# A change to a kernel

A Trainium2 kernel in raw Bass. Each change is traced through the code before it is run; then its result is given, and at the end why.

## The inputs

From the reference program:

~~~python
kernel_name = 'mk_perceiver_d2_seqx_r2_d7f2dc'
~~~

The reference program's inputs, by name, type and shape:

~~~text
x: float32 [1, 512, 512]
ctx_1024: float32 [1, 8192, 512]
mask_S2_ik0: int32 [8192]
L0_xattn_qkv_w: float32 [1536, 512]
L0_xattn_proj_w: float32 [512, 512]
L0_xattn_proj_b: float32 [512]
L0_attn_sin: float32 [2048, 32]
L0_attn_cos: float32 [2048, 32]
L0_attn_decay: float32 [16, 2, 1]
L0_attn_Wq: float32 [512, 512]
L0_attn_Wv: float32 [512, 512]
L0_attn_Wo: float32 [512, 512]
L0_attn_Wg: float32 [512, 512]
L0_attn_ln_g: float32 [512]
L0_attn_ln_b: float32 [512]
L0_ffn_w_gate: float32 [1536, 512]
L0_ffn_w_up: float32 [1536, 512]
L0_ffn_w_down: float32 [512, 1536]
L1_xattn_Wq: float32 [512, 512]
L1_xattn_Wkv: float32 [64, 512]
L1_xattn_Wc: float32 [512, 512]
L1_attn_W_in: float32 [2320, 512]
L1_attn_conv_w: float32 [1280, 4]
L1_attn_conv_b: float32 [1280]
L1_attn_dt_bias: float32 [16]
L1_attn_A_log: float32 [16]
L1_attn_D: float32 [16]
L1_attn_norm_w: float32 [1024]
L1_attn_W_out: float32 [512, 1024]
L1_ffn_w1: float32 [2048, 512]
L1_ffn_conv_w: float32 [2048, 1, 3]
L1_ffn_conv_b: float32 [2048]
L1_ffn_w2: float32 [512, 2048]
~~~

## The kernel

This version passes the check below. Parts that the changes do not touch are left out, as marked.

~~~python
from contextlib import ExitStack
import concourse.bass as bass
from concourse import mybir
F32 = mybir.dt.float32
F16 = mybir.dt.float16
BF16 = mybir.dt.bfloat16
I32 = mybir.dt.int32
U32 = mybir.dt.uint32
ALU = mybir.AluOpType
ACT = mybir.ActivationFunctionType
AX = mybir.AxisListType
RMAX = bass.bass_isa.ReduceOp.max
RADD = bass.bass_isa.ReduceOp.add
P = 128
D = 512
DT = D // P
N = 512
NT = N // P
M = 8192
MT = M // P
CH = 4
NCH = MT // CH
PAIRS = NCH // 2
EPS = 1e-5
ROUND = 12582912.0
FF0 = 1536
F0T = FF0 // P
QB = 32
ATT_H = 16
DH = D // ATT_H
SSM_H = 16
SSM_P = 64
SSM_I = SSM_H * SSM_P
SSM_N = 128
CONV = SSM_I + 2 * SSM_N
CVT = CONV // P
IT = SSM_I // P
PROJ = 2 * SSM_I + 2 * SSM_N + SSM_H
FF1 = 2048
F1T = FF1 // P
QP = PROJ // 4
W_UP = 64.0
NEG = -1e30
Q_SCALE = float(D // 8) ** -0.5
def layout(v, np):
    def arr(name):
        return np.asarray(v[name])
    def blocks32(w):
        o, i = w.shape
        return w.reshape(o // QB, QB, i // P, P // QB, QB).transpose(3, 1, 2, 0, 4).reshape(P, (i // P) * o)
    def columns(x):
        return x.reshape(-1, P).T
# ... lines 53 to 56 left out
    out = {
# ... lines 58 to 70 left out
        "Wk1T": np.tile(wkv[:DH].T, (1, P // DH)), "Wv1T": np.tile(wkv[DH:].T, (1, P // DH)),
# ... lines 72 to 82 left out
def perceiver_kernel(nc, a, out, stages=6):
    ctx = ExitStack()
    with ctx:
        def sb(name, shape, dt):
            return ctx.enter_context(nc.sbuf_tensor(name, shape, dt))
        def sem(name):
            return ctx.enter_context(nc.semaphore(name))
        X = sb("X", [P, NT, D], F32)
        XN = sb("XN", [P, NT, D], F32)
        XT = sb("XT", [P, DT, N], F32)
        IDENT = sb("IDENT", [P, P], F32)
        ONES = sb("ONES", [P, P], F32)
        MEANW = sb("MEANW", [P, P], F32)
        UPPER = sb("UPPER", [P, P], F32)
        IDENTB = sb("IDENTB", [P, P], BF16)
        FUTUREB = sb("FUTUREB", [P, P], BF16)
        ZROW = sb("ZROW", [1, D], F16)
        MASKI = sb("MASKI", [P, MT], I32)
        MASK = sb("MASK", [P, MT], F32)
        W_RECIP = sb("W_RECIP", [P, 8], F32)
        W_MEAN = sb("W_MEAN", [P, 2], F32)
        MASKC = sb("MASKC", [P, 2, CH], F32)
        EPSC = sb("EPSC", [P, 1], F32)
        STATS = sb("STATS", [P, NT, 6], F32)
        MV = sb("MV", [P, NT, 2], F32)
        STD = sb("STD", [P, NT], F32)
        RSTD = sb("RSTD", [P, NT], F32)
        COLS = sb("COLS", [P, 64], F32)
        SM = sb("SM", [P, 64], F32)
        arena = sb("arena", [P, 178 * 256], F32)
        PS = ctx.enter_context(nc.psum_tensor("PS", [P, 8, 512], F32))
        def view(at, shape, dt=F32):
            size = 2 if dt in (F16, BF16) else 4
            n = 1
            for s in shape:
                n *= s
            v = arena[:, at // 4:(at + n * size) // 4]
            if dt != F32:
                v = v.bitcast(dt)
            if len(shape) == 1:
                return v
            if len(shape) == 2:
                return v.rearrange("p (a b) -> p a b", a=shape[0])
            return v.rearrange("p (a b c) -> p a b c", a=shape[0], b=shape[1])
        K = 1024
        def marks(*names):
            return {name: n + 1 for n, name in enumerate(names)}
        PE_MARK = marks("s0_close", "s0_den", "s1_mean", "s1_var", "s4_dt_psum", "s4_sums", "s5_row_psum", "s5_mag_psum", "s5_scale_psum")
        DVE_MARK = marks("s0_mask", "s1_rstd", "w_scale", "s3_memidx", "s4_dtb", "s4_dta", "s4_sums_read", "s5_xinv", "s5_row", "s5_scale",
                          "s5_out_scale")
        ACT_MARK = marks("s1_std", "s4_softplus", "s4_rms")
        POOL_MARK = marks("s0_primed", "const_ready", "s1_wall", "s3_primed", "s3_iota", "s4_pad", "s5_pad")
# ... lines 135 to 147 left out
        ln_rstd = sem("ln_rstd")
        ln_xn = sem("ln_xn")
        xt_psum = sem("xt_psum")
        xt_ready = sem("xt_ready")
        dve_order = sem("dve_order")
        settled = sem("settled")
        act_order = sem("act_order")
        pool_order = sem("pool_order")
        def settle(eng):
            eng.sem_inc(settled, 1)
        def norm_tile(dve, stage, t):
            n = NT * stage + t + 1
            dve.bn_stats(STATS[:, t, :], X[:, t, :]).then_inc(ln_stats, 1)
            dve.wait_ge(ln_stats, n)
            dve.bn_aggr(MV[:, t, :], STATS[:, t, :]).then_inc(ln_var, 1)
            dve.wait_ge(ln_std, n)
            dve.reciprocal(RSTD[:, t:t + 1], STD[:, t:t + 1]).then_inc(ln_rstd, 1)
            dve.wait_ge(ln_rstd, n)
            return dve.tensor_scalar(XN[:, t, :], X[:, t, :], MV[:, t, 0:1], RSTD[:, t:t + 1],
                                     ALU.subtract, ALU.mult)
        def norm_act(act, stage):
            for t in range(NT):
                act.wait_ge(ln_var, NT * stage + t + 1)
                act.activation(STD[:, t:t + 1], MV[:, t, 1:2], ACT.Sqrt, bias=EPSC[:, 0:1]).then_inc(ln_std, 1)
        def add_tile(dve, stage, t):
            dve.wait_ge(out_psum, NT * stage + t + 1)
            dve.tensor_tensor(X[:, t, :], PS[:, 4 + t, :], X[:, t, :], ALU.add).then_inc(x_done, 1)
            dve.wait_ge(x_done, NT * stage + t + 1)
        def turn_tile(pe, stage, t):
            pe.wait_ge(ln_xn, NT * stage + t + 1)
            for c in range(DT):
                ins = pe.transpose(PS[:, c, t * P:(t + 1) * P], XN[:, t, c * P:(c + 1) * P], IDENT[:, :])
                if t == NT - 1:
                    ins.then_inc(xt_psum, 1)
        def matmul_split(pe, out, weights, moving, c, n):
            (w_hi, w_lo), (m_hi, m_lo) = weights, moving
            pe.matmul(out, w_hi, m_hi, start=(c == 0), stop=False)
            pe.matmul(out, w_hi, m_lo, start=False, stop=False)
            return pe.matmul(out, w_lo, m_hi, start=False, stop=(c == n - 1))
        def transpose_x_act(act, stage):
            for c in range(DT):
                act.wait_ge(xt_psum, DT * stage + c + 1)
                act.copy(XT[:, c, :], PS[:, c, :]).then_inc(xt_ready, 1)
        class Order:
            def __init__(self, eng, s):
                self.eng, self.s, self.n = eng, s, 0
            def add(self, n):
                self.n += n
            def __call__(self, ins):
                self.n += 1
                ins.then_inc(self.s, 1)
                self.eng.wait_ge(self.s, self.n)
            def note(self, ins):
                self.n += 1
                ins.then_inc(self.s, 1)
            def wait(self):
                self.eng.wait_ge(self.s, self.n)
        ST = view(0, [MT, N])
        CR = view(128 * K, [2, CH, 512])
        CHI = view(144 * K, [2, CH, 512], F16)
        CLO = view(152 * K, [2, CH, 512], F16)
        QHI = view(160 * K, [DT, N], F16)
        QLO = view(164 * K, [DT, N], F16)
        PHI = view(160 * K, [CH, N], F16)
        PLO = view(172 * K, [CH, N], F16)
        PSUMS = view(164 * K, [N])
        RUNMAX = view(168 * K, [N])
        COLMAX = view(170 * K, [N])
        WQ = view(0, [DT, D])
        WK = view(8 * K, [DT, D])
        WQK = view(16 * K, [DT, D])
        PROJT = XN
        WVT = XT
        O = view(0, [NT, D])
        Z = view(8 * K, [DT, D])
        BIAS = view(16 * K, [D])
# ... lines 224 to 249 left out
        BANKS = 8
        AHEAD_SPLIT = 2
        AHEAD_TILES = CH + 1
        AHEAD_BANK = BANKS
# ... lines 254 to 480 left out
        RW = view(18 * K, [4, DT, D])
        STATE = view(50 * K, [DT, N])
        SQ = STATE
        Y = view(58 * K, [DT, N])
        GATE = view(66 * K, [DT, N])
        RSTDB = view(74 * K, [N])
        WABS = view(0, [2, 2048])
        LAM, LNG, LNB = SM[:, 0:DT], SM[:, DT:2 * DT], SM[:, 2 * DT:3 * DT]
# ... lines 489 to 496 left out
        def s1_loads(sp):
            for n, name in enumerate(("WvT", "WqT", "WgT", "WoT")):
                sp.dma_start(RW[:, n], a[name].rearrange("(t p) c -> p t c", p=P)).then_inc(w_in[1], 16)
            for dst, name in ((LAM, "lam"), (LNG, "lng"), (LNB, "lnb")):
                sp.dma_start(dst, a[name]).then_inc(w_in[1], 16)
        def s1_pool(pool, link):
            scale_pieces(pool, 0, 10)
            pool.wait_ge(s1_abs, 8)
            pool.partition_all_reduce(COLS[:, 56:64], COLS[:, 48:56], P, RADD).then_inc(pool_marks, 1)
        def s1_act(act, link):
            act.wait_ge(x_done, NT * 1)
            for r in range(2):
                act.dma_start(WABS[:, r, :], a["w12"][r]).then_inc(raw_in[r], 16)
            transpose_x_act(act, 1)
            for e in range(DT):
                for r in (2 * e, 2 * e + 1):
                    act.wait_ge(raw_in[r % 2], 16 * (r // 2 + 1))
                    act.activation(WABS[:, r % 2, :], WABS[:, r % 2, :], ACT.Abs,
                                   accum_out=COLS[:, 48 + r:49 + r]).then_inc(s1_abs, 1)
                add_round(act, 3 + e)
                if e < DT - 1:
                    for r in (2 * e + 2, 2 * e + 3):
                        act.wait_ge(s1_abs, r - 1)
                        act.dma_start(WABS[:, r % 2, :], a["w12"][r]).then_inc(raw_in[r % 2], 16)
                act.wait_ge(s1_proj, 3 * e + 3)
                act.activation(GATE[:, e, :], PS[:, (3 * e + 2) % 8, :], ACT.Silu).then_inc(s1_gate, 1)
            add_round(act, 7)
            for e in range(DT):
                act.wait_ge(s1_cent, e + 1)
                act.activation(SQ[:, e, :], Y[:, e, :], ACT.Square).then_inc(s1_sq, 1)
            act.wait_ge(pe_marks, PE_MARK["s1_var"])
            act.activation(RSTDB, PS[:, 5, :], ACT.Sqrt, bias=EPSC[:, 0:1]).then_inc(act_marks, 1)
            norm_act(act, 2)
        def s1_dve(dve, link):
# ... lines 531 to 543 left out
            for e in range(DT):
                dve.tensor_tensor(Y[:, e, :], Y[:, e, :], PS[:, 4, :], ALU.subtract).then_inc(s1_cent, 1)
            dve.wait_ge(act_marks, ACT_MARK["s1_std"])
            dve.reciprocal(RSTDB, RSTDB).then_inc(dve_marks, 1)
# ... lines 548 to 565 left out
        def s1_pe(pe):
            pe.wait_ge(w_in[1], 7 * 16)
            for e in range(DT):
                for n in range(3):
# ... lines 570 to 572 left out
                    for c in range(DT):
                        if g == 0:
                            pe.wait_ge(xt_ready, DT + c + 1)
                        ins = pe.matmul(PS[:, g % 8, :], RW[:, n, c, e * P:(e + 1) * P], XT[:, c, :],
                                        start=(c == 0), stop=(c == DT - 1))
# ... lines 578 to 593 left out
        UP = view(0, [F0T, N])
        GT = view(24 * K, [F0T, N])
        SG = view(48 * K, [F0T, N])
        PIECE = FF0
        PIECES = 3 * F0T * D // PIECE
        FRAW = view(76 * K, [4, PIECE])
        NBLK = PIECE // QB
        BSC = view(100 * K, [PIECES, NBLK])
        BRC = view(102 * K + 512, [PIECES, NBLK])
        FW = view(106 * K, [3, F0T * D])
        FWP = view(106 * K, [PIECES, PIECE])
        GTW = FW[:, 0].rearrange("p (t o) -> p t o", t=DT)
        UPW = FW[:, 1].rearrange("p (t o) -> p t o", t=DT)
        DNW = FW[:, 2].rearrange("p (t o) -> p t o", t=F0T)
        TILE_MAG = SM[:, 40:64].rearrange("p (a b) -> p a b", a=2)
        SLICES = 3
        PER = F0T // SLICES
        AM = COLS[:, 8:13]
        AR = COLS[:, 16:21]
        SC = COLS[:, 24:29]
        RC = COLS[:, 32:37]
        s2_raw = [sem(f"s2_raw{i}") for i in range(4)]
        s2_brc = sem("s2_brc")
        s2_scaled = sem("s2_scaled")
        s2_rounded = sem("s2_rounded")
        s2_w = sem("s2_w")
        s2_scale = sem("s2_scale")
        s2_mag = sem("s2_mag")
        s2_tmag = sem("s2_tmag")
        s2_all = sem("s2_all")
        s2_up_psum = sem("s2_up_psum")
        s2_up = sem("s2_up")
        s2_gt_psum = sem("s2_gt_psum")
        s2_gt = sem("s2_gt")
# ... lines 628 to 635 left out
        def s2_loads(sp):
            for p in range(PIECES):
                if p >= 4:
                    sp.wait_ge(s2_w, p - 3)
                sp.dma_start(FRAW[:, p % 4, :], a["ffnB"][p]).then_inc(s2_raw[p % 4], 16)
        def requantise(dve, link, p):
            if p < PIECES:
                dve.wait_ge(s2_raw[p % 4], 16 * (p // 4 + 1))
                w = FRAW[:, p % 4, :].rearrange("p (k s) -> p k s", s=QB)
                link(dve.tensor_reduce(BSC[:, p, :], w, AX.X, ALU.max, apply_absolute_value=True))
                link(dve.tensor_scalar(BSC[:, p, :], BSC[:, p, :], 1.0 / 7.0, 1e-12, ALU.mult, ALU.max))
                dve.reciprocal(BRC[:, p, :], BSC[:, p, :]).then_inc(s2_brc, 1)
            if p >= 2:
                p -= 2
                w = FRAW[:, p % 4, :].rearrange("p (k s) -> p k s", s=QB)
                dve.wait_ge(s2_rounded, p + 1)
                link(dve.scalar_tensor_tensor(out=w, in0=w, scalar=ROUND,
                                              in1=BSC[:, p, :].unsqueeze(2).to_broadcast([P, NBLK, QB]),
                                              op0=ALU.subtract, op1=ALU.mult))
                dve.transpose(FWP[:, p, :], FRAW[:, p % 4, :]).then_inc(s2_w, 1)
        def scale_pieces(pool, start, end):
            for p in range(start, end):
                w = FRAW[:, p % 4, :].rearrange("p (k s) -> p k s", s=QB)
                pool.wait_ge(s2_brc, p + 1)
                pool.tensor_tensor(w, w, BRC[:, p, :].unsqueeze(2).to_broadcast([P, NBLK, QB]),
                                   ALU.mult).then_inc(s2_scaled, 1)
        def add_round(act, p):
            act.wait_ge(s2_scaled, p + 1)
            act.activation(FRAW[:, p % 4, :], FRAW[:, p % 4, :], ACT.Copy, bias=ROUND).then_inc(s2_rounded, 1)
        def tiles(v, k):
            return v[:, k * PER:(k + 1) * PER, :]
        def s2_pool(pool, link):
            for n in range(4):
                if n == 1:
                    scale_pieces(pool, 10, PIECES)
                pool.wait_ge(s2_mag, n + 1)
                pool.partition_all_reduce(AR[:, n:n + 1], AM[:, n:n + 1], P, RMAX).then_inc(s2_all, 1)
            pool.wait_ge(s2_scale, 4)
            for k in range(SLICES):
                link(pool.tensor_scalar(tiles(UP, k), tiles(UP, k), RC[:, 3:4], ROUND, ALU.mult, ALU.add))
                pool.tensor_scalar(tiles(UP, k), tiles(UP, k), -ROUND, SC[:, 3:4], ALU.add, ALU.mult).then_inc(s2_up_q, 1)
            pool.wait_ge(s2_mag, 5)
            pool.partition_all_reduce(AR[:, 4:5], AM[:, 4:5], P, RMAX).then_inc(s2_all, 1)
        def take_up(act, start, end):
            for g in range(start, end):
                act.wait_ge(s2_up_psum, g + 1)
                act.copy(UP[:, g, :], PS[:, (F0T + g) % 8, :]).then_inc(s2_up, 1)
        def s2_act(act, link):
            transpose_x_act(act, 2)
            for g in range(F0T):
                act.wait_ge(s2_gt_psum, g + 1)
                act.copy(GT[:, g, :], PS[:, g % 8, :]).then_inc(s2_gt, 1)
                if g % 2 == 0 and g < 8:
                    add_round(act, 8 + g // 2)
            act.wait_ge(s2_scale, 2)
            for k in range(SLICES):
                act.activation(tiles(GT, k), tiles(GT, k), ACT.Copy, scale=RC[:, 1:2], bias=ROUND).then_inc(s2_gt_r, 1)
            take_up(act, 0, 3)
            for k in range(SLICES):
                act.wait_ge(s2_gt_q, k + 1)
                act.activation(tiles(SG, k), tiles(GT, k), ACT.Sigmoid).then_inc(s2_sg, 1)
                take_up(act, 3 + k, 4 + k)
            for k in range(SLICES):
                act.wait_ge(s2_sg, k + 1)
                act.activation(tiles(SG, k), tiles(SG, k), ACT.Copy, scale=65536.0, bias=ROUND).then_inc(s2_sg_r, 1)
                take_up(act, 6 + k, 7 + k)
            take_up(act, 9, F0T)
            act.wait_ge(s2_scale, 3)
            for k in range(SLICES):
                act.activation(tiles(GT, k), tiles(GT, k), ACT.Copy, scale=RC[:, 2:3], bias=ROUND).then_inc(s2_p_r, 1)
            act.wait_ge(s2_scale, 5)
            for k in range(SLICES):
                act.activation(tiles(GT, k), tiles(GT, k), ACT.Copy, scale=RC[:, 4:5], bias=ROUND).then_inc(s2_h_r, 1)
            norm_act(act, 3)
        def s2_dve(dve, link):
            def scale_of(n, last=None):
                dve.wait_ge(s2_all, n + 1)
                if last is not None:
                    link(dve.tensor_scalar(AR[:, n:n + 1], AR[:, n:n + 1], SC[:, last:last + 1], None, ALU.mult))
                link(dve.tensor_scalar(SC[:, n:n + 1], AR[:, n:n + 1], 1.0 / 32767.0, 1e-12, ALU.mult, ALU.max))
                if last is None:
                    dve.reciprocal(RC[:, n:n + 1], SC[:, n:n + 1]).then_inc(s2_scale, 1)
                else:
                    link(dve.reciprocal(RC[:, n:n + 1], SC[:, n:n + 1]))
                    dve.tensor_scalar(RC[:, n:n + 1], RC[:, n:n + 1], SC[:, last:last + 1], None,
                                      ALU.mult).then_inc(s2_scale, 1)
                dve.wait_ge(s2_scale, n + 1)
# ... lines 723 to 725 left out
            link(dve.tensor_scalar(XN[:, :, :], XN[:, :, :], RC[:, 0:1], ROUND, ALU.mult, ALU.add))
            for t in range(NT):
                dve.tensor_scalar(XN[:, t, :], XN[:, t, :], ROUND, SC[:, 0:1], ALU.subtract, ALU.mult).then_inc(ln_xn, 1)
            def tile_magnitude(n, v, g, copied):
                dve.wait_ge(copied, g + 1)
                dve.tensor_reduce(TILE_MAG[:, n, g:g + 1], v[:, g, :], AX.X, ALU.max,
                                  apply_absolute_value=True).then_inc(s2_tmag, 1)
            for g in range(F0T):
                tile_magnitude(0, GT, g, s2_gt)
                if g % 2 and g < 8:
                    requantise(dve, link, 10 + g // 2)
            dve.wait_ge(s2_tmag, NT + F0T)
            dve.tensor_reduce(AM[:, 1:2], TILE_MAG[:, 0, :], AX.X, ALU.max).then_inc(s2_mag, 1)
            scale_of(1)
# ... lines 740 to 745 left out
            for k in range(SLICES):
# ... lines 747 to 752 left out
                if k < 2:
                    for g in range(4 + 2 * k, 6 + 2 * k):
                        tile_magnitude(1, UP, g, s2_up)
            dve.wait_ge(s2_tmag, NT + F0T + 8 + SLICES)
            dve.tensor_reduce(AM[:, 2:3], TILE_MAG[:, 0, 0:SLICES], AX.X, ALU.max).then_inc(s2_mag, 1)
            scale_of(2)
            for g in range(8, F0T):
                tile_magnitude(1, UP, g, s2_up)
            dve.wait_ge(s2_tmag, NT + 2 * F0T + SLICES)
            dve.tensor_reduce(AM[:, 3:4], TILE_MAG[:, 1, :], AX.X, ALU.max).then_inc(s2_mag, 1)
            scale_of(3)
            for k in range(SLICES):
# ... lines 765 to 768 left out
                dve.tensor_reduce(TILE_MAG[:, 1, k:k + 1], tiles(GT, k), AX.XY, ALU.max,
                                  apply_absolute_value=True).then_inc(s2_tmag, 1)
            dve.wait_ge(s2_tmag, NT + 2 * F0T + 2 * SLICES)
            dve.tensor_reduce(AM[:, 4:5], TILE_MAG[:, 1, 0:SLICES], AX.X, ALU.max).then_inc(s2_mag, 1)
            scale_of(4, last=2)
# ... lines 774 to 780 left out
        def s2_pe(pe):
            for t in range(NT):
                turn_tile(pe, 2, t)
            for n, (w, psum) in enumerate(((GTW, s2_gt_psum), (UPW, s2_up_psum))):
                pe.wait_ge(s2_w, 4 * n + 4)
                for g in range(F0T):
                    at = n * F0T + g
                    if at >= 8:
                        if at - 8 < F0T:
                            pe.wait_ge(s2_gt, at - 7)
                        else:
                            pe.wait_ge(s2_up, at - 7 - F0T)
                    for c in range(DT):
                        if at == 0:
                            pe.wait_ge(xt_ready, DT * 2 + c + 1)
                        ins = pe.matmul(PS[:, at % 8, :], w[:, c, g * P:(g + 1) * P], XT[:, c, :],
                                        start=(c == 0), stop=(c == DT - 1))
                    ins.then_inc(psum, 1)
            pe.wait_ge(s2_w, PIECES)
            for g in range(F0T):
                pe.wait_ge(s2_hid, g // PER + 1)
                for t in range(NT):
                    ins = pe.matmul(PS[:, 4 + t, :], GT[:, g, t * P:(t + 1) * P], DNW[:, g, :],
                                    start=(g == 0), stop=(g == F0T - 1))
                    if g == F0T - 1:
                        ins.then_inc(out_psum, 1)
            for t in range(NT):
                turn_tile(pe, 3, t)
# ... lines 809 to 818 left out
        QS = view(146 * K, [DT, N])
        TRAW = view(154 * K, [2048])
        TMID = view(162 * K, [2048])
        TOP8 = view(170 * K, [2, NT, 8])
        IDX8 = view(171 * K, [2, NT, 8], U32)
        TOPV = view(172 * K, [NCH, NT])
        TOPI = view(172 * K + 512, [NCH, NT])
        FROM_END = view(173 * K, [NCH, NT], I32)
        FROM_ENDF = view(173 * K + 512, [NCH, NT])
        BEST = view(174 * K, [NT])
        MEMIDX = view(174 * K + 64, [NT], U32)
        NMAX = view(174 * K + 512, [NT * ATT_H])
        RS3 = view(175 * K, [NT * ATT_H])
        MEM = view(106 * K, [NT, D])
        MEMT = view(114 * K, [DT, N])
        MKT = view(122 * K, [N])
        MVAL = view(124 * K, [NT, DH])
        PB = view(126 * K, [6, N])
        ATTT = view(138 * K, [DT, N])
        PTB = view(154 * K, [2, NT, N])
        WINH = view(0, [4 * DT, QP], F16)
        WINL = view(18 * K + 512, [4 * DT, QP], F16)
        WINRAW = [XN[:, 2 * b:2 * b + 2, :].rearrange("p a b -> p (a b)")[:, 0:QP] for b in range(2)]
        UNITS = NT * ATT_H
        LAG = 4
# ... lines 844 to 875 left out
        def s3_sp(sp):
            sp.wait_ge(s2_w, PIECES)
            sp.dma_start(WQ1, a["Wq1T"].rearrange("(t p) c -> p t c", p=P)).then_inc(w_in[3], 16)
            sp.dma_start(WK1, a["Wk1T"].rearrange("(t p) c -> p t c", p=P)).then_inc(w_in[3], 16)
# ... lines 880 to 943 left out
            def turn(u):
                h, t = u // NT, u % NT
                act.wait_ge(s3_pt_psum, u + 1)
                if h >= 2:
                    act.wait_ge(s3_pv, h - 1)
                act.copy(PTB[:, h % 2, :, t * P:(t + 1) * P],
                         PS[:, 4 + u % 2, :].rearrange("p (m l) -> p m l", m=NT)).then_inc(s3_pt[1], 1)
# ... lines 951 to 1001 left out
            def turn(u):
                h, t = u // NT, u % NT
                dve.wait_ge(s3_pt_psum, u + 1)
                if h >= 2:
                    dve.wait_ge(s3_pv, h - 1)
                dve.tensor_copy(PTB[:, h % 2, :, t * P:(t + 1) * P],
                                PS[:, 4 + u % 2, :].rearrange("p (m l) -> p m l", m=NT)).then_inc(s3_pt[0], 1)
# ... lines 1009 to 1021 left out
        def s3_pe(pe):
            pe.wait_ge(w_in[3], 64)
            for e in range(DT):
                for c in range(DT):
                    if e == 0:
                        pe.wait_ge(xt_ready, DT * 3 + c + 1)
                    ins = pe.matmul(PS[:, 4 + e, :], WQ1[:, c, e * P:(e + 1) * P], XT[:, c, :],
                                    start=(c == 0), stop=(c == DT - 1))
# ... lines 1030 to 1063 left out
            def logits(u):
                h, t = u // NT, u % NT
                rows = slice(DH * (h % 4), DH * (h % 4) + DH)
                if u >= 4:
                    pe.wait_ge(s3_p, u - 3)
                pe.matmul(PS[:, u % 4, :], QS[rows, h // 4, t * P:(t + 1) * P], MKT[rows, :],
                          start=True, stop=True).then_inc(s3_logits, 1)
            def turn(u):
                pe.wait_ge(s3_pn, u + 1)
                if u >= 2:
                    pe.wait_ge(s3_pt[u % 2], u // 2)
                for m in range(NT):
                    ins = pe.transpose(PS[:, 4 + u % 2, m * P:(m + 1) * P], PB[:, u % 6, m * P:(m + 1) * P],
                                       IDENT[:, :])
                ins.then_inc(s3_pt_psum, 1)
            def weigh(h):
                pe.wait_ge(s3_pt[0], 2 * h + 2)
                pe.wait_ge(s3_pt[1], 2 * h + 2)
                if h >= 8:
                    pe.wait_ge(s3_attt, h // 4 - 1)
                for m in range(NT):
                    ins = pe.matmul(PS[DH * (h % 4):DH * (h % 4) + DH, 6 + (h // 4) % 2, :], MVAL[:, m, :],
                                    PTB[:, h % 2, m, :], start=(m == 0), stop=(m == NT - 1))
                ins.then_inc(s3_pv, 1)
# ... lines 1088 to 1102 left out
            turn_tile(pe, 4, NT - 1)
        WIN_HI = view(0, [DT, PROJ], F16)
        WIN_LO = view(18 * K + 512, [DT, PROJ], F16)
        XT_HI = XT[:, 0:2, :].rearrange("p a b -> p (a b)").bitcast(F16).rearrange("p (c n) -> p c n", c=DT)
        XT_LO = XT[:, 2:4, :].rearrange("p a b -> p (a b)").bitcast(F16).rearrange("p (c n) -> p c n", c=DT)
        WOUT = view(37 * K, [IT, D])
        XBC = view(85 * K, [CVT, N + 3])
        CV = view(106 * K, [CVT, N])
        ZG = view(127 * K, [NT, SSM_I])
        YS = view(143 * K, [NT, SSM_I])
        DTX = view(85 * K, [SSM_I + SSM_P])
        WDTX = view(90 * K, [SSM_I])
        DECAY = view(94 * K, [SSM_H, P])
        BNAT = view(163 * K, [P])
        HS = view(102 * K, [SSM_I])
        TMP = view(159 * K, [SSM_I])
        YT = view(106 * K, [IT, N])
        SMALL = 164 * K
        CONVW = view(SMALL, [CVT, 4])
        CONVB = view(SMALL + 256, [CVT])
        DTB = view(SMALL + 512, [SSM_H])
        ALOG = view(SMALL + 768, [SSM_H])
        SSMD = view(SMALL + 1024, [SSM_H])
        NORMW = view(SMALL + 1280, [IT])
        DTV = view(SMALL + 1536, [NT, SSM_H])
        DTA = view(SMALL + 1792, [NT, SSM_H])
        DTVA = view(SMALL + 1536, [2 * NT, SSM_H])
        SUMS = view(SMALL + 3584, [2, NT, SSM_H])
        DTE = view(SMALL + 2048, [NT, SSM_H])
        LA = view(SMALL + 2304, [3, SSM_H])
        ELA = view(SMALL + 2560, [3, SSM_H])
        NLA = view(SMALL + 2816, [SSM_H])
        MS = view(SMALL + 3072, [NT])
        RMS = view(SMALL + 3328, [NT])
        s4_xt_hi = sem("s4_xt_hi")
        s4_conv_psum = sem("s4_conv_psum")
        s4_conv_in = sem("s4_conv_in")
        s4_conv = sem("s4_conv")
# ... lines 1141 to 1153 left out
        s4_state = sem("s4_state")
        s4_hs = sem("s4_hs")
        s4_ys = sem("s4_ys")
        s4_ms = sem("s4_ms")
        s4_yn = sem("s4_yn")
        s4_yt_psum = sem("s4_yt_psum")
        s4_yt = sem("s4_yt")
        def heads(v, n=SSM_H):
            return v.rearrange("p (h c) -> p h c", h=n)
        def s4_loads(sp):
            sp.dma_start(WOUT, a["WoutT"].rearrange("(t p) c -> p t c", p=P)).then_inc(w_in[4], 16)
        def s4_sp(sp):
            sp.wait_ge(x_done, NT * 4)
            for dst, name in ((CONVW, "convw"), (CONVB, "convb"), (NORMW, "normw")):
                sp.dma_start(dst, a[name]).then_inc(small_in, 16)
            for dst, name in ((DTB, "dtb"), (ALOG, "alog"), (SSMD, "ssmd")):
                sp.dma_start(dst, a[name].partition_broadcast(P)).then_inc(small_in, 16)
        def s4_pool(pool, link):
            pool.wait_ge(x_done, NT * 4)
            pool.memset(XBC[:, :, 0:3], 0.0).then_inc(pool_marks, 1)
        def s4_act(act, link):
            for c in range(DT):
                act.wait_ge(xt_psum, DT * 4 + c + 1)
                act.copy(XT_HI[:, c, :], PS[:, c, :]).then_inc(s4_xt_hi, 1)
            act.wait_ge(dve_marks, DVE_MARK["s4_dtb"])
            link(act.activation(DTE, DTV, ACT.Abs))
            link(act.activation(DTE, DTE, ACT.Exp, scale=-1.0))
            act.wait_ge(small_in, 8 * 16)
            link(act.activation(ALOG, ALOG, ACT.Exp))
            act.activation(DTE, DTE, ACT.Ln, bias=1.0).then_inc(act_marks, 1)
            for g in range(CVT + 2):
                if g < CVT:
                    act.wait_ge(s4_conv_psum, g + 1)
                    act.activation(XBC[:, g, 3:], PS[:, g % 4, :], ACT.Copy, scale=1.0 / W_UP).then_inc(s4_conv_in, 1)
                if g >= 2:
                    act.wait_ge(s4_conv, g - 1)
                    act.activation(CV[:, g - 2, :], CV[:, g - 2, :], ACT.Silu).then_inc(s4_cv, 1)
            for g in range(2 * NT):
                act.wait_ge(s4_z_psum, g + 1)
                act.activation(ZG[:, g // 2, (g % 2) * 512:(g % 2 + 1) * 512], PS[:, 4 + g % 2, :],
                               ACT.Silu, scale=1.0 / W_UP).then_inc(s4_z, 1)
            for q in range(NT):
                act.wait_ge(s4_la, q + 1)
                act.activation(ELA, LA, ACT.Exp).then_inc(s4_ela, 1)
                if q:
                    act.wait_ge(s4_intra, q)
                for h in range(SSM_H):
                    act.wait_ge(s4_decay_psum, (SSM_H * q + h) // 4 + 1)
                    ins = act.activation(DECAY[:, h, :], PS[:, 4 + h // 4, (h % 4) * P:(h % 4 + 1) * P], ACT.Exp,
                                         bias=NLA[:, h:h + 1])
                    if h % 4 == 3:
                        ins.then_inc(s4_decay, 1)
            for q in range(NT):
                act.wait_ge(s4_ys, q + 1)
                act.activation(ZG[:, q, :], YS[:, q, :], ACT.Square, accum_out=MS[:, q:q + 1]).then_inc(s4_ms, 1)
                act.wait_ge(s4_ms, q + 1)
            act.activation(RMS, MS, ACT.Sqrt, scale=1.0 / SSM_I, bias=EPSC[:, 0:1]).then_inc(act_marks, 1)
            for c in range(IT):
                act.wait_ge(s4_yt_psum, c + 1)
                if c == 0:
                    act.wait_ge(small_in, 8 * 16)
                act.activation(YT[:, c, :], PS[:, c % 4, :], ACT.Copy, scale=NORMW[:, c:c + 1]).then_inc(s4_yt, 1)
            norm_act(act, 5)
        def s4_dve(dve, link):
            for c in range(DT):
                dve.wait_ge(s4_xt_hi, c + 1)
                dve.tensor_tensor(XT_LO[:, c, :], PS[:, c, :], XT_HI[:, c, :], ALU.subtract).then_inc(xt_ready, 1)
            dve.wait_ge(small_in, 8 * 16)
            dve.wait_ge(pe_marks, PE_MARK["s4_dt_psum"])
            dve.scalar_tensor_tensor(out=DTV, in0=PS[:, 6, :].rearrange("p (t c) -> p t c", t=NT)[:, :, P - SSM_H:],
# ... lines 1224 to 1248 left out
            for q in range(NT):
# ... lines 1250 to 1254 left out
                link(dve.tensor_scalar(NLA, LA[:, 0, :], -1.0, None, ALU.mult))
                dve.tensor_tensor(LA[:, 1, :], LA[:, 2, :], LA[:, 0, :], ALU.subtract).then_inc(s4_la, 1)
                link(dve.tensor_copy(BNAT, PS[:, 2, 0:P]))
                xs = PS[:, 0:2, :].rearrange("p a (h c) -> p (a h) c", c=SSM_P)
# ... lines 1259 to 1278 left out
                dve.wait_ge(s4_z, 2 * q + 2)
                dve.tensor_tensor(YS[:, q, :], YS[:, q, :], ZG[:, q, :], ALU.mult).then_inc(s4_ys, 1)
                dve.wait_ge(s4_hs, q + 1)
                link(dve.tensor_tensor(heads(HS), heads(HS), ELA[:, 2, :].unsqueeze(2).to_broadcast([P, SSM_H, SSM_P]),
# ... lines 1283 to 1287 left out
            for q in range(NT):
                dve.tensor_scalar(YS[:, q, :], YS[:, q, :], RMS[:, q:q + 1], None, ALU.mult).then_inc(s4_yn, 1)
            for t in range(NT):
                add_tile(dve, 4, t)
                quantise_row_tile(dve, link, t)
        def s4_pe(pe):
            pe.wait_ge(s3_win_lo, 4 * DT + 2)
            for t in range(NT):
                cols = slice(t * P, (t + 1) * P)
                for c in range(DT):
                    if t == 0:
                        pe.wait_ge(xt_ready, DT * 4 + c + 1)
                    ins = matmul_split(pe, PS[:, 6, cols], (XT_HI[:, c, cols], XT_LO[:, c, cols]),
                                       (WIN_HI[:, c, PROJ - P:PROJ], WIN_LO[:, c, PROJ - P:PROJ]), c, DT)
# ... lines 1302 to 1326 left out
            for q in range(NT):
# ... lines 1328 to 1333 left out
                pe.transpose(PS[:, 2, 0:P], CV[:, IT, cols], IDENT[:, :])
                pe.matmul(PS[:, 3, 0:P], CV[:, IT, cols], CV[:, IT + 1, cols], start=True, stop=True).then_inc(s4_small, 1)
                if q == 0:
                    pe.wait_ge(dve_marks, DVE_MARK["s4_sums_read"])
# ... lines 1338 to 1379 left out
        XQT = view(85 * K, [DT, N], BF16)
        HT = view(89 * K, [F1T, N + 2])
        CO = view(122 * K, [F1T, N])
        HQ = view(154 * K, [F1T, N], BF16)
        ROWSC = view(170 * K, [N])
        AMX = view(172 * K, [N])
        FCW = view(0, [F1T, 3])
        FCB = view(1 * K, [F1T])
        HABS = view(2 * K, [4, N])
        TAP1 = view(10 * K, [2, N])
        XCL = COLS[:, 0:4]
        XSC = COLS[:, 4:8]
        XINV = COLS[:, 8:12]
        HCL = COLS[:, 12:16]
        HSC = COLS[:, 16:20]
        OSC = COLS[:, 20:24]
        s5_h_psum = sem("s5_h_psum")
        s5_h = sem("s5_h")
        s5_tap0 = sem("s5_tap0")
        s5_tap1 = sem("s5_tap1")
        s5_tap = sem("s5_tap")
        s5_conv = sem("s5_conv")
        s5_silu = sem("s5_silu")
        s5_habs = sem("s5_habs")
        s5_mag = sem("s5_mag")
        s5_scaled = sem("s5_scaled")
        s5_rounded = sem("s5_rounded")
        s5_hq = sem("s5_hq")
        def s5_sp(sp):
            sp.wait_ge(x_done, NT * 5)
            sp.dma_start(FCW, a["fconvw"]).then_inc(w_in[5], 16)
            sp.dma_start(FCB, a["fconvb"]).then_inc(w_in[5], 16)
        def s5_pool(pool, link):
            pool.wait_ge(x_done, NT * 5)
            pool.memset(HT[:, :, 0:1], 0.0)
            pool.memset(HT[:, :, N + 1:N + 2], 0.0).then_inc(pool_marks, 1)
            for g in range(F1T):
                pool.wait_ge(s5_h, g + 1)
                if g >= 2:
                    pool.wait_ge(s5_tap, g - 1)
                pool.tensor_scalar(TAP1[:, g % 2, :], HT[:, g, 1:N + 1], FCW[:, g, 1:2], 1.0,
                                   ALU.mult, ALU.mult).then_inc(s5_tap1, 1)
                pool.wait_ge(s5_tap0, g + 1)
                pool.wait_ge(s5_tap1, g + 1)
                pool.tensor_tensor(CO[:, g, :], CO[:, g, :], TAP1[:, g % 2, :], ALU.add).then_inc(s5_tap, 1)
            for g in range(F1T):
                pool.wait_ge(s5_rounded, g + 1)
                pool.tensor_scalar(HQ[:, g, :], CO[:, g, :], 1.0, -ROUND, ALU.mult, ALU.add).then_inc(s5_hq, 1)
        def s5_act(act, link):
            for c in range(DT):
                act.wait_ge(xt_psum, DT * 5 + c + 1)
                act.copy(XQT[:, c, :], PS[:, c, :]).then_inc(xt_ready, 1)
            act.wait_ge(w_in[5], 32)
            act.wait_ge(pool_marks, POOL_MARK["s5_pad"])
            for g in range(F1T + 2):
# ... lines 1435 to 1438 left out
                if g >= 2:
                    d = g - 2
                    act.wait_ge(s5_conv, d + 1)
                    act.activation(CO[:, d, :], CO[:, d, :], ACT.Silu).then_inc(s5_silu, 1)
                    act.wait_ge(s5_silu, d + 1)
                    if d >= 4:
                        act.wait_ge(s5_mag, d - 2)
                    act.activation(HABS[:, d % 4, :], CO[:, d, :], ACT.Abs).then_inc(s5_habs, 1)
            for g in range(F1T):
                act.wait_ge(s5_scaled, g + 1)
                act.activation(CO[:, g, :], CO[:, g, :], ACT.Copy, bias=ROUND).then_inc(s5_rounded, 1)
        def quantise_row_tile(dve, link, t):
            link(norm_tile(dve, 5, t))
            link(dve.tensor_reduce(XCL[:, t:t + 1], XN[:, t, :], AX.X, ALU.max, apply_absolute_value=True))
            link(dve.tensor_scalar(XCL[:, t:t + 1], XCL[:, t:t + 1], 1e-5, None, ALU.max))
            link(dve.reciprocal(XSC[:, t:t + 1], XCL[:, t:t + 1]))
            link(dve.tensor_scalar(XSC[:, t:t + 1], XSC[:, t:t + 1], 127.0, None, ALU.mult))
            link(dve.tensor_scalar(XN[:, t, :], XN[:, t, :], XSC[:, t:t + 1], ROUND, ALU.mult, ALU.add))
            dve.tensor_scalar(XN[:, t, :], XN[:, t, :], ROUND, None, ALU.subtract).then_inc(ln_xn, 1)
        def s5_dve(dve, link):
            dve.tensor_scalar(XINV, XCL, 1.0 / 127.0, W_MEAN[:, 0:1], ALU.mult, ALU.mult).then_inc(dve_marks, 1)
# ... lines 1460 to 1464 left out
            for g in range(F1T + 4):
                if g < F1T:
                    dve.wait_ge(s5_h_psum, g + 1)
                    dve.tensor_tensor(HT[:, g, 1:N + 1], PS[:, g % 8, :], ROWSC, ALU.mult).then_inc(s5_h, 1)
                if 2 <= g < F1T + 2:
                    d = g - 2
                    dve.wait_ge(s5_tap, d + 1)
                    dve.scalar_tensor_tensor(out=CO[:, d, :], in0=HT[:, d, 2:N + 2], scalar=FCW[:, d, 2:3],
                                             in1=CO[:, d, :], op0=ALU.mult, op1=ALU.add).then_inc(s5_conv, 1)
                if g >= 4:
                    d = g - 4
# ... lines 1476 to 1481 left out
            link(dve.reciprocal(HSC, HCL))
            dve.tensor_scalar(HSC, HSC, 127.0, None, ALU.mult).then_inc(dve_marks, 1)
            dve.tensor_scalar(OSC, HCL, 1.0 / 127.0, W_MEAN[:, 1:2], ALU.mult, ALU.mult).then_inc(dve_marks, 1)
            dve.wait_ge(pe_marks, PE_MARK["s5_scale_psum"])
            for g in range(F1T):
                dve.tensor_tensor(CO[:, g, :], CO[:, g, :], PS[:, 6, :], ALU.mult).then_inc(s5_scaled, 1)
            dve.wait_ge(dve_marks, DVE_MARK["s5_out_scale"])
            for t in range(NT):
# ... lines 1490 to 1492 left out
        def s5_pe(pe):
# ... lines 1494 to 1500 left out
            for g in range(F1T):
                if g >= 8:
                    pe.wait_ge(s5_h, g - 7)
                for c in range(DT):
                    if g == 0:
                        pe.wait_ge(xt_ready, DT * 5 + c + 1)
                    ins = pe.matmul(PS[:, g % 8, :], W1B[:, c, g * P:(g + 1) * P], XQT[:, c, :],
                                    start=(c == 0), stop=(c == DT - 1))
# ... lines 1509 to 1525 left out
        SP_PARTS = [s0_sp, (lambda *a: None), (lambda *a: None), s3_sp, s4_sp, s5_sp]
        POOL_PARTS = [s0_pool, s1_pool, s2_pool, s3_pool, s4_pool, s5_pool]
        ACT_PARTS = [s0_act, s1_act, s2_act, s3_act, s4_act, s5_act]
        DVE_PARTS = [s0_dve, s1_dve, s2_dve, s3_dve, s4_dve, s5_dve]
        PE_PARTS = [s0_pe, s1_pe, s2_pe, s3_pe, s4_pe, s5_pe]
# ... lines 1531 to 1533 left out
        def _(sp):
            sp.dma_start(X[:, :, :], a["x"].rearrange("(t p) c -> p t c", p=P)).then_inc(x_in, 16)
            for part in SP_PARTS[:stages]:
                part(sp)
            sp.wait_ge(x_done, NT * stages)
            sp.dma_start(out.rearrange("(t p) c -> p t c", p=P), X[:, :, :]).then_inc(out_done, 16)
            sp.wait_ge(out_done, 16)
        @block.gpsimd
        def _(pool):
            link = Order(pool, pool_order)
            setup_pool(pool, link)
            for part in POOL_PARTS[:stages]:
                part(pool, link)
        @block.scalar
        def _(act):
            link = Order(act, act_order)
            act.wait_ge(pool_marks, POOL_MARK["const_ready"])
            for part in ACT_PARTS[:stages]:
                part(act, link)
        @block.vector
        def _(dve):
            link = Order(dve, dve_order)
            dve.wait_ge(x_in, 16)
            dve.wait_ge(pool_marks, POOL_MARK["const_ready"])
            for part in DVE_PARTS[:stages]:
                part(dve, link)
        @block.tensor
        def _(pe):
            pe.wait_ge(pool_marks, POOL_MARK["const_ready"])
            for part in PE_PARTS[:stages]:
                part(pe)
def kernel(**inputs):
# ... lines 1566 to 1571 left out
    for name, value in layout(inputs, np).items():
        value = np.ascontiguousarray(value)
        arrays[f"in_{name}"] = value
        aps[name] = nc.dram_tensor(f"in_{name}", value.shape, mb.dt.from_np(value.dtype), kind="ExternalInput").ap()
    out = nc.dram_tensor("out_latents", (N, D), F32, kind="ExternalOutput").ap()
# ... lines 1577 to 1580 left out
~~~

## The check

Each version is built for the chip and then run in the instruction-level simulator with its race detector on. The run must end, and the outputs must be finite and agree with the reference within bounds. A version can fail by a data race, a semaphore race, a deadlock, NaN or inf, wrong values, a read of memory that it has not written, or a refusal by the build. The simulator fills memory that was never written with NaN and refuses most reads of bytes that still belong to an earlier tile. The race detector takes semaphore waits and drains, with what follows from them, as order. Queue order serves between TensorE's matmuls and transposes, except in the row-tile case below; on another engine it does not order a compute instruction's write after an earlier compute instruction's read, whatever the distance. It also counts as data races, when nothing orders them, two engines on one PSUM bank and 32-partition quadrant, reads included; two matmuls from different row tiles of one tiling mode into one bank and quadrant; and two Pool instructions in which different Q7 cores both read or both write the same 16 partitions, the cores being counted from each operand's start partition. A wait on an engine's compute instruction covers its earlier compute instructions. Most reads of SBUF or PSUM bytes last written under another tensor's name are refused, padding included.

## Change 1, to the kernel above

~~~diff
--- before.py
+++ after.py
@@ -148,6 +148,7 @@
         ln_rstd = sem("ln_rstd")
         ln_xn = sem("ln_xn")
         xt_psum = sem("xt_psum")
+        xt_hi = sem("xt_hi")
         xt_ready = sem("xt_ready")
         dve_order = sem("dve_order")
         settled = sem("settled")
@@ -202,6 +203,16 @@
                 ins.then_inc(self.s, 1)
             def wait(self):
                 self.eng.wait_ge(self.s, self.n)
+        XT_HI = XT[:, 0:2, :].rearrange("p a b -> p (a b)").bitcast(F16).rearrange("p (c n) -> p c n", c=DT)
+        XT_LO = XT[:, 2:4, :].rearrange("p a b -> p (a b)").bitcast(F16).rearrange("p (c n) -> p c n", c=DT)
+        def split_x_act(act, stage):
+            for c in range(DT):
+                act.wait_ge(xt_psum, DT * stage + c + 1)
+                act.copy(XT_HI[:, c, :], PS[:, c, :]).then_inc(xt_hi, 1)
+        def split_x_dve(dve, before):
+            for c in range(DT):
+                dve.wait_ge(xt_hi, DT * before + c + 1)
+                dve.tensor_tensor(XT_LO[:, c, :], PS[:, c, :], XT_HI[:, c, :], ALU.subtract).then_inc(xt_ready, 1)
         ST = view(0, [MT, N])
         CR = view(128 * K, [2, CH, 512])
         CHI = view(144 * K, [2, CH, 512], F16)
@@ -600,11 +611,13 @@
         NBLK = PIECE // QB
         BSC = view(100 * K, [PIECES, NBLK])
         BRC = view(102 * K + 512, [PIECES, NBLK])
-        FW = view(106 * K, [3, F0T * D])
-        FWP = view(106 * K, [PIECES, PIECE])
-        GTW = FW[:, 0].rearrange("p (t o) -> p t o", t=DT)
-        UPW = FW[:, 1].rearrange("p (t o) -> p t o", t=DT)
-        DNW = FW[:, 2].rearrange("p (t o) -> p t o", t=F0T)
+        SPLIT = 8
+        FW_HI = view(106 * K, [SPLIT, PIECE], F16)
+        FW_LO = view(130 * K, [SPLIT, PIECE], F16)
+        FWP = view(154 * K, [PIECES - SPLIT, PIECE])
+        GU_HI = view(106 * K, [2, DT, FF0], F16)
+        GU_LO = view(130 * K, [2, DT, FF0], F16)
+        DNW = view(154 * K, [F0T, D])
         TILE_MAG = SM[:, 40:64].rearrange("p (a b) -> p a b", a=2)
         SLICES = 3
         PER = F0T // SLICES
@@ -617,6 +630,8 @@
         s2_scaled = sem("s2_scaled")
         s2_rounded = sem("s2_rounded")
         s2_w = sem("s2_w")
+        s2_w_hi = sem("s2_w_hi")
+        s2_w_lo = sem("s2_w_lo")
         s2_scale = sem("s2_scale")
         s2_mag = sem("s2_mag")
         s2_tmag = sem("s2_tmag")
@@ -645,6 +660,9 @@
                 link(dve.tensor_reduce(BSC[:, p, :], w, AX.X, ALU.max, apply_absolute_value=True))
                 link(dve.tensor_scalar(BSC[:, p, :], BSC[:, p, :], 1.0 / 7.0, 1e-12, ALU.mult, ALU.max))
                 dve.reciprocal(BRC[:, p, :], BSC[:, p, :]).then_inc(s2_brc, 1)
+                if p < SPLIT:
+                    dve.wait_ge(s2_brc, p + 1)
+                    link(dve.tensor_scalar(BSC[:, p, :], BSC[:, p, :], W_UP, None, ALU.mult))
             if p >= 2:
                 p -= 2
                 w = FRAW[:, p % 4, :].rearrange("p (k s) -> p k s", s=QB)
@@ -652,16 +670,26 @@
                 link(dve.scalar_tensor_tensor(out=w, in0=w, scalar=ROUND,
                                               in1=BSC[:, p, :].unsqueeze(2).to_broadcast([P, NBLK, QB]),
                                               op0=ALU.subtract, op1=ALU.mult))
-                dve.transpose(FWP[:, p, :], FRAW[:, p % 4, :]).then_inc(s2_w, 1)
+                if p >= 2:
+                    dve.wait_ge(s2_w_lo, min(p - 1, SPLIT))
+                dve.transpose(FWP[:, p % 2 if p < SPLIT else p - SPLIT, :], FRAW[:, p % 4, :]).then_inc(s2_w, 1)
+        def piece_low(pool, p):
+            pool.wait_ge(s2_w_hi, p + 1)
+            pool.tensor_tensor(FW_LO[:, p, :], FWP[:, p % 2, :], FW_HI[:, p, :], ALU.subtract).then_inc(s2_w_lo, 1)
         def scale_pieces(pool, start, end):
             for p in range(start, end):
                 w = FRAW[:, p % 4, :].rearrange("p (k s) -> p k s", s=QB)
                 pool.wait_ge(s2_brc, p + 1)
                 pool.tensor_tensor(w, w, BRC[:, p, :].unsqueeze(2).to_broadcast([P, NBLK, QB]),
                                    ALU.mult).then_inc(s2_scaled, 1)
+                if 3 <= p < SPLIT + 3:
+                    piece_low(pool, p - 3)
         def add_round(act, p):
             act.wait_ge(s2_scaled, p + 1)
             act.activation(FRAW[:, p % 4, :], FRAW[:, p % 4, :], ACT.Copy, bias=ROUND).then_inc(s2_rounded, 1)
+            if 2 <= p < SPLIT + 2:
+                act.wait_ge(s2_w, p - 1)
+                act.activation(FW_HI[:, p - 2, :], FWP[:, p % 2, :], ACT.Copy).then_inc(s2_w_hi, 1)
         def tiles(v, k):
             return v[:, k * PER:(k + 1) * PER, :]
         def s2_pool(pool, link):
@@ -679,12 +707,12 @@
         def take_up(act, start, end):
             for g in range(start, end):
                 act.wait_ge(s2_up_psum, g + 1)
-                act.copy(UP[:, g, :], PS[:, (F0T + g) % 8, :]).then_inc(s2_up, 1)
+                act.activation(UP[:, g, :], PS[:, (F0T + g) % 8, :], ACT.Copy, scale=1.0 / W_UP).then_inc(s2_up, 1)
         def s2_act(act, link):
-            transpose_x_act(act, 2)
+            split_x_act(act, 2)
             for g in range(F0T):
                 act.wait_ge(s2_gt_psum, g + 1)
-                act.copy(GT[:, g, :], PS[:, g % 8, :]).then_inc(s2_gt, 1)
+                act.activation(GT[:, g, :], PS[:, g % 8, :], ACT.Copy, scale=1.0 / W_UP).then_inc(s2_gt, 1)
                 if g % 2 == 0 and g < 8:
                     add_round(act, 8 + g // 2)
             act.wait_ge(s2_scale, 2)
@@ -726,6 +754,7 @@
             link(dve.tensor_scalar(XN[:, :, :], XN[:, :, :], RC[:, 0:1], ROUND, ALU.mult, ALU.add))
             for t in range(NT):
                 dve.tensor_scalar(XN[:, t, :], XN[:, t, :], ROUND, SC[:, 0:1], ALU.subtract, ALU.mult).then_inc(ln_xn, 1)
+            split_x_dve(dve, 0)
             def tile_magnitude(n, v, g, copied):
                 dve.wait_ge(copied, g + 1)
                 dve.tensor_reduce(TILE_MAG[:, n, g:g + 1], v[:, g, :], AX.X, ALU.max,
@@ -781,8 +810,8 @@
         def s2_pe(pe):
             for t in range(NT):
                 turn_tile(pe, 2, t)
-            for n, (w, psum) in enumerate(((GTW, s2_gt_psum), (UPW, s2_up_psum))):
-                pe.wait_ge(s2_w, 4 * n + 4)
+            for n, psum in enumerate((s2_gt_psum, s2_up_psum)):
+                pe.wait_ge(s2_w_lo, 4 * n + 4)
                 for g in range(F0T):
                     at = n * F0T + g
                     if at >= 8:
@@ -793,8 +822,9 @@
                     for c in range(DT):
                         if at == 0:
                             pe.wait_ge(xt_ready, DT * 2 + c + 1)
-                        ins = pe.matmul(PS[:, at % 8, :], w[:, c, g * P:(g + 1) * P], XT[:, c, :],
-                                        start=(c == 0), stop=(c == DT - 1))
+                        cols = slice(g * P, (g + 1) * P)
+                        ins = matmul_split(pe, PS[:, at % 8, :], (GU_HI[:, n, c, cols], GU_LO[:, n, c, cols]),
+                                           (XT_HI[:, c, :], XT_LO[:, c, :]), c, DT)
                     ins.then_inc(psum, 1)
             pe.wait_ge(s2_w, PIECES)
             for g in range(F0T):
@@ -1103,8 +1133,6 @@
             turn_tile(pe, 4, NT - 1)
         WIN_HI = view(0, [DT, PROJ], F16)
         WIN_LO = view(18 * K + 512, [DT, PROJ], F16)
-        XT_HI = XT[:, 0:2, :].rearrange("p a b -> p (a b)").bitcast(F16).rearrange("p (c n) -> p c n", c=DT)
-        XT_LO = XT[:, 2:4, :].rearrange("p a b -> p (a b)").bitcast(F16).rearrange("p (c n) -> p c n", c=DT)
         WOUT = view(37 * K, [IT, D])
         XBC = view(85 * K, [CVT, N + 3])
         CV = view(106 * K, [CVT, N])
@@ -1134,7 +1162,6 @@
         NLA = view(SMALL + 2816, [SSM_H])
         MS = view(SMALL + 3072, [NT])
         RMS = view(SMALL + 3328, [NT])
-        s4_xt_hi = sem("s4_xt_hi")
         s4_conv_psum = sem("s4_conv_psum")
         s4_conv_in = sem("s4_conv_in")
         s4_conv = sem("s4_conv")
@@ -1154,7 +1181,6 @@
         s4_state = sem("s4_state")
         s4_hs = sem("s4_hs")
         s4_ys = sem("s4_ys")
-        s4_ms = sem("s4_ms")
         s4_yn = sem("s4_yn")
         s4_yt_psum = sem("s4_yt_psum")
         s4_yt = sem("s4_yt")
@@ -1172,9 +1198,7 @@
             pool.wait_ge(x_done, NT * 4)
             pool.memset(XBC[:, :, 0:3], 0.0).then_inc(pool_marks, 1)
         def s4_act(act, link):
-            for c in range(DT):
-                act.wait_ge(xt_psum, DT * 4 + c + 1)
-                act.copy(XT_HI[:, c, :], PS[:, c, :]).then_inc(s4_xt_hi, 1)
+            split_x_act(act, 4)
             act.wait_ge(dve_marks, DVE_MARK["s4_dtb"])
             link(act.activation(DTE, DTV, ACT.Abs))
             link(act.activation(DTE, DTE, ACT.Exp, scale=-1.0))
@@ -1205,8 +1229,7 @@
                         ins.then_inc(s4_decay, 1)
             for q in range(NT):
                 act.wait_ge(s4_ys, q + 1)
-                act.activation(ZG[:, q, :], YS[:, q, :], ACT.Square, accum_out=MS[:, q:q + 1]).then_inc(s4_ms, 1)
-                act.wait_ge(s4_ms, q + 1)
+                link(act.activation(ZG[:, q, :], YS[:, q, :], ACT.Square, accum_out=MS[:, q:q + 1]))
             act.activation(RMS, MS, ACT.Sqrt, scale=1.0 / SSM_I, bias=EPSC[:, 0:1]).then_inc(act_marks, 1)
             for c in range(IT):
                 act.wait_ge(s4_yt_psum, c + 1)
@@ -1215,9 +1238,7 @@
                 act.activation(YT[:, c, :], PS[:, c % 4, :], ACT.Copy, scale=NORMW[:, c:c + 1]).then_inc(s4_yt, 1)
             norm_act(act, 5)
         def s4_dve(dve, link):
-            for c in range(DT):
-                dve.wait_ge(s4_xt_hi, c + 1)
-                dve.tensor_tensor(XT_LO[:, c, :], PS[:, c, :], XT_HI[:, c, :], ALU.subtract).then_inc(xt_ready, 1)
+            split_x_dve(dve, 1)
             dve.wait_ge(small_in, 8 * 16)
             dve.wait_ge(pe_marks, PE_MARK["s4_dt_psum"])
             dve.scalar_tensor_tensor(out=DTV, in0=PS[:, 6, :].rearrange("p (t c) -> p t c", t=NT)[:, :, P - SSM_H:],
@@ -1396,10 +1417,8 @@
         s5_h_psum = sem("s5_h_psum")
         s5_h = sem("s5_h")
         s5_tap0 = sem("s5_tap0")
-        s5_tap1 = sem("s5_tap1")
         s5_tap = sem("s5_tap")
         s5_conv = sem("s5_conv")
-        s5_silu = sem("s5_silu")
         s5_habs = sem("s5_habs")
         s5_mag = sem("s5_mag")
         s5_scaled = sem("s5_scaled")
@@ -1417,10 +1436,9 @@
                 pool.wait_ge(s5_h, g + 1)
                 if g >= 2:
                     pool.wait_ge(s5_tap, g - 1)
-                pool.tensor_scalar(TAP1[:, g % 2, :], HT[:, g, 1:N + 1], FCW[:, g, 1:2], 1.0,
-                                   ALU.mult, ALU.mult).then_inc(s5_tap1, 1)
+                link(pool.tensor_scalar(TAP1[:, g % 2, :], HT[:, g, 1:N + 1], FCW[:, g, 1:2], 1.0,
+                                        ALU.mult, ALU.mult))
                 pool.wait_ge(s5_tap0, g + 1)
-                pool.wait_ge(s5_tap1, g + 1)
                 pool.tensor_tensor(CO[:, g, :], CO[:, g, :], TAP1[:, g % 2, :], ALU.add).then_inc(s5_tap, 1)
             for g in range(F1T):
                 pool.wait_ge(s5_rounded, g + 1)
@@ -1439,8 +1457,7 @@
                 if g >= 2:
                     d = g - 2
                     act.wait_ge(s5_conv, d + 1)
-                    act.activation(CO[:, d, :], CO[:, d, :], ACT.Silu).then_inc(s5_silu, 1)
-                    act.wait_ge(s5_silu, d + 1)
+                    link(act.activation(CO[:, d, :], CO[:, d, :], ACT.Silu))
                     if d >= 4:
                         act.wait_ge(s5_mag, d - 2)
                     act.activation(HABS[:, d % 4, :], CO[:, d, :], ACT.Abs).then_inc(s5_habs, 1)
~~~

### Trace

**Step 1. The diff in order.**
- A semaphore `xt_hi` is added. `XT_HI`/`XT_LO` (fp16 views of XT) move up, with `split_x_act` and `split_x_dve` over banks 0..3.
- `FW` becomes `FW_HI` (106K..130K), `FW_LO` (130K..154K) and `FWP` with four fp32 pieces (154K..178K). `GU_HI`, `GU_LO` and `DNW` alias them.
- `s2_w_hi` and `s2_w_lo` are added.
- `requantise` scales BSC by 64 for p < 8, waits on `s2_w_lo`, and writes slot `p % 2` or `p - 8`.
- `piece_low` is added on Pool, called from `scale_pieces` for 3 <= p < 11.
- `add_round` gains a wait on `s2_w` and a write of `FW_HI` for 2 <= p < 10.
- `take_up` and the GT copy scale by 1/64; `s2_act` and `s2_dve` split x; `s2_pe` uses `matmul_split` and waits on `s2_w_lo`.
- Stage 4 uses the shared helpers. `s4_xt_hi`, `s4_ms`, `s5_tap1` and `s5_silu` are replaced by `xt_hi` or `link`.

**Step 2. XT split.** Stage 2 is the first user: `dve.wait_ge(xt_hi, DT * before + c + 1)` with before = 0 asks 1..4; stage 4 asks 5..8, after ACT's second four increments. DVE reads bank c only after ACT's copy of bank c finished, so the two engines do not meet there. `xt_ready` still rises four per stage. PE's first matmul at bank 0 waits `xt_ready` 9, which follows DVE's read of bank 0, and c = 1..3 ask 10..12 before banks 1..3 are reused. Ordered.

**Step 3. Sizes and operands.** PIECES = 3·12·512/1536 = 12. FW_HI takes 8·1536·2 = 24576 bytes, FW_LO the same, FWP 4·6144 = 24576; the end is 178K, equal to the arena. GU_HI [2, 4, 1536] has 12288 elements, as FW_HI has. DNW [12, 512] is 6144 elements, as FWP's four pieces. All these operands are in SBUF, so Pool's `piece_low` touches no PSUM. PE reads fp16 against fp16.

**Step 4. BSC scaling.** Does the in-place multiply by 64 disturb the reciprocal? `dve.wait_ge(s2_brc, p + 1)` stands before it, so the reciprocal has read. The quantised weight becomes 64 times larger and `1.0 / W_UP` undoes that at the PSUM copies. Pieces 8..11 keep unit scale for DNW. Consistent.

**Step 5. FWP slots.** Piece q overwrites slot q % 2, last used by q − 2. The wait asks `s2_w_lo >= q - 1`, meaning lows 0..q−2 are done, and each low follows its high through `pool.wait_ge(s2_w_hi, p + 1)`. q = 2 asks 1; q = 5 asks 4; q = 8 asks 7 and slot 0 held piece 6; q = 9 asks 8 and slot 1 held piece 7. Pieces 10 and 11 take fresh slots. No overwrite is exposed.

**Step 6. Early trips of the new three-engine ring.** `requantise(2)` raises `s2_brc` to 3, then transposes piece 0 (`s2_w` = 1) after `s2_rounded` 1. Pool scales 2. `add_round(2)` rounds and, with `s2_w` >= 1, writes FW_HI piece 0 (`s2_w_hi` = 1). Pool scales 3, then `piece_low(0)` asks `s2_w_hi` 1: met. `requantise(4)` asks `s2_w_lo` 1: met. The calls for pieces 0..2 on ACT and 0..9 on DVE lie in lines left out; the printed ones on ACT are `add_round(act, 3 + e)`, `add_round(act, 7)`, and 8 onward in s2_act.

**Step 7. The middle.** At Pool p = 8, `piece_low(5)` asks `s2_w_hi` 6, given by `add_round(7)`, the last one in `s1_act`. That needs `s2_w` 6, i.e. piece 5 transposed in `requantise(7)`, which asks `s2_w_lo` 4 from Pool p = 6. Progress continues.

**Step 8. The last trip of `scale_pieces(pool, 0, 10)`.** At p = 9, `3 <= 9 < 11`, so `piece_low(pool, 6)` runs inside s1_pool and asks `s2_w_hi >= 7`. Which instruction makes it 7? The seventh high is piece 6, written by `add_round(8)`. `s1_act` stops at `add_round(act, 7)`; 8 is called in `s2_act` at g = 0, after `act.wait_ge(s2_gt_psum, 1)`. So after stage 1's ACT code, `s2_w_hi` is 6.

Does `s2_gt_psum` 1 come without Pool? PE's `s2_pe` first runs `turn_tile(pe, 2, t)`, which waits `ln_xn >= 9`. The stage 2 increments of `ln_xn` are on the DVE line `XN ... ROUND, SC[:, 0:1] ... then_inc(ln_xn, 1)`, after a multiply by `RC[:, 0:1]`. RC column 0 and SC column 0 come from `scale_of(0)`; the call sits in left-out lines 723 to 725, but `scale_of(1)` waits `s2_scale >= 2`, so one scale precedes it. `scale_of(0)` opens with `dve.wait_ge(s2_all, 1)`.

`s2_all` 1 is raised by `pool.partition_all_reduce(AR[:, n:n + 1], ...)` at n = 0 in `s2_pool`. Pool reaches that only after `s1_pool` ends, and `s1_pool` is held in `piece_low(6)`.

**Step 9. Can the circle open elsewhere?** Pool waits for ACT's eighth round; ACT waits for PE's first gate bank; PE waits for DVE's quantised XN; DVE waits for Pool's first all-reduce. Each engine's waits are taken in its program order, and none of the four signals has another printed source. The earlier code had no such wait in `scale_pieces`: it asked only `s2_brc`, met by `requantise(9)` in stage 1, so Pool went on to the all-reduce. The circle does not depend on timing.

**Step 10. Remaining places.** The Pool TAP1, ACT Silu and MS replacements by `link` keep a wait after each instruction, and Order counts its own semaphore. GU_HI reads on PE need `s2_w_lo` 4 and 8, which cover the highs. Whether left-out stage 0 code still uses 154K..166K when piece 0 or 1 is transposed cannot be read from the printed lines.

**Step 11. Forecast.** The deadlock of step 8 is met on every schedule, with Pool stopped at `s2_w_hi` 7 while it stands at 6. No printed line shows a race or a build refusal ahead of it. The run is expected to stop in stage 2.

Verdict before the run: it deadlocks (chance of passing: 3 in 100).

### Result

The version deadlocked.

~~~text
DeadlockException: Deadlock detected!
simulate(): machine quiescent with 73 timeline(s) still parked — deadlock:
  core 0 I-1191: parked on SemWait { wait: SyncWait { sync_type: semaphore, id: 116, ant_name: Some("ln_var"), wait_mode: sem_ge_imm, wait_value: Some(9), wait_reg: None }, receive_overhead_ns: 8 }
  core 0 I-151: parked on SemWait { wait: SyncWait { sync_type: semaphore, id: 168, ant_name: Some("s2_w"), wait_mode: sem_ge_imm, wait_value: Some(12), wait_reg: None }, receive_overhead_ns: 0 }
  core 0 I-2620: parked on SemWait { wait: SyncWait { sync_type: semaphore, id: 103, ant_name: Some("pool_marks"), wait_mode: sem_ge_imm, wait_value: Some(3), wait_reg: None }, receive_overhead_ns: 7 }
[cut]
~~~

## Trying a fix

Step 8 found this fault: `s1_pool` needs a seventh `s2_w_hi` at p = 9. Pool therefore never raises `pool_marks` 3 (`s1_wall`), and `ln_var` 9 in `norm_act(act, 2)` starves likewise. The cut message omits Pool's line. Lagging lows by four makes p = 9 need six highs.

~~~diff
--- before.py
+++ after.py
@@ -683,6 +683,6 @@
                 pool.tensor_tensor(w, w, BRC[:, p, :].unsqueeze(2).to_broadcast([P, NBLK, QB]),
                                    ALU.mult).then_inc(s2_scaled, 1)
-                if 3 <= p < SPLIT + 3:
-                    piece_low(pool, p - 3)
+                if 4 <= p < SPLIT + 4:
+                    piece_low(pool, p - 4)
         def add_round(act, p):
             act.wait_ge(s2_scaled, p + 1)
~~~

Stage 1 now ends with `piece_low(5)`, met by `add_round(7)`. Lows 6 and 7 follow at p = 10 and 11, after `add_round(8)` and `add_round(9)`, so all eight lows are issued. `requantise(p)` raises `s2_brc` before it waits for the low that Pool issues at the same p, so the later lows close no new circle. The remaining risk is what the deadlock hid, such as the split's values. Chance of passing: 80 in 100.

The patched version passed the check.

The pass confirms that a lag of four lets Pool leave `s1_pool`, and no second fault showed in the simulator (not run on a chip). The patch cures the fault. The earlier calls of `requantise`, for 0 to 9, on which it rests lie in lines left out, so only the pass bears out that they come in time. With the patch `requantise(p)`, for p from 4 to 11, waits for a low that Pool issues after scaling piece p, not p - 1. Moving piece 6's `FW_HI` write into `s1_act`, behind `add_round(7)`, might also serve; that turns on where the left-out lines call `requantise(8)`, and it was not tested.

## Why change 1 failed

A wait is met only if the awaited increment can be issued without anything that stands behind that wait in its own engine's program. This follows from the program order of the code. Before the change `scale_pieces` asked only for `s2_brc`, which, as the earlier version's pass shows, is supplied in full for the trips of `s1_pool`. The Trainium skill's page on debugging hangs names unsatisfiable semaphore waits as a cause, so a chip would hang too (not run).

The trace in hindsight. The forecast of a deadlock was right, and step 8 decided it.

Steps 9 and 11 place the stops too late. Step 9, "ACT waits for PE's first gate bank": ACT is parked earlier, in `norm_act(act, 2)` at the end of `s1_act`. Step 9, "DVE waits for Pool's first all-reduce", meaning `s2_all` 1: DVE likely stops earlier, at the mark of the reduce in `s1_pool` itself. Step 11, "expected to stop in stage 2": Pool and ACT are still in `s1_pool` and `s1_act`. Step 9 also miscounts in "ACT's eighth round": the round is `add_round(8)`, the ninth counted from `add_round(0)`.

Steps 6 and 8 rested partly on left-out lines. The patched version's pass settles step 10's doubt about 154K..166K for the simulator.

To carry over. When a new wait is put into a helper that several stages call with different ranges, find for each trip of each call where the awaited increment is issued, and check every wait that the issuing engine meets first, including those on the waiter's own next signals.
